# A change to a kernel

A Trainium2 kernel in raw Bass. Each change is traced through the code before it is run; then its result is given, and at the end why.

## The inputs

The reference program's inputs, by name, type and shape:

~~~text
x: float32 [1, 48, 128, 128]
L0_conv_qkv_w: float32 [144, 48]
L0_conv_dw_w: float32 [144, 1, 3, 3]
L0_conv_proj_w: float32 [48, 48]
L0_conv_temperature: float32 [1, 1, 1]
L1_conv_w_in: float32 [288, 48]
L1_conv_w_dw: float32 [288, 1, 3, 3]
L1_conv_fft_mask: float32 [288, 1, 1, 8, 5]
L1_conv_w_out: float32 [48, 144]
L2_conv_A_log: float32 [192, 192]
L2_conv_D_param: float32 [192]
L2_conv_W_B: float32 [192, 192]
L2_conv_b_B: float32 [192]
L2_conv_W_C: float32 [192, 192]
L2_conv_b_C: float32 [192]
L2_conv_W_dt: float32 [192, 192]
L2_conv_b_dt: float32 [192]
L3_conv_w1_off: float32 [48, 48, 3, 3]
L3_conv_b1_off: float32 [48]
L3_conv_w2_off: float32 [4, 48, 1, 1]
L3_conv_b2_off: float32 [4]
L3_conv_w1_mod: float32 [48, 48, 3, 3]
L3_conv_b1_mod: float32 [48]
L3_conv_w2_mod: float32 [48, 48, 1, 1]
L3_conv_b2_mod: float32 [48]
~~~

## The kernel

This version passes the check below. Parts that the changes do not touch are left out, as marked.

~~~python
import numpy as np
from contextlib import ExitStack
import concourse.bass as bass
from concourse import mybir
F32 = mybir.dt.float32
BF16 = mybir.dt.bfloat16
F16 = mybir.dt.float16
I32 = mybir.dt.int32
U32 = mybir.dt.uint32
ALU = mybir.AluOpType
ACT = mybir.ActivationFunctionType
AX = mybir.AxisListType
ds = bass.ds
C = 48
H = W = 128
NPIX = H * W
LO = slice(0, C)
HI = slice(64, 64 + C)
SPAN = 64 + C
GUARD_BELOW = 7
ROWS = 1 + H + GUARD_BELOW
BLK = 512
P = 128
class Names:
    def __init__(self, nc, ctx, tag):
        self.nc, self.ctx, self.tag = nc, ctx, tag
    def sb(self, name, shape, dt=F32):
        return self.ctx.enter_context(self.nc.sbuf_tensor(f"{self.tag}_{name}", shape, dt))
    def ps(self, name, shape, dt=F32):
# ... lines 30 to 64 stand in the diff
        avg = n.ps("avg", [SPAN, 2])
        stats, aggregated, group_mean, moments, group_var = (
            sems.stats, sems.aggregated, sems.group_mean, sems.moments, sems.group_var)
        step, root, normalised = sems.step, sems.root, sems.normalised
# ... lines 69 to 74 stand in the diff
        mean, rstd, shift = w[HI, 0:1], norm[HI, 0:1], norm[HI, 1:2]
# ... lines 76 to 85 stand in the diff
            dve.wait_ge(step, steps + 1)
            nc.vector.tensor_tensor(dev[HI, 0:1], mv[HI, 0:1], mean, ALU.subtract).then_inc(step, 1)
            dve.wait_ge(step, steps + 2)
            nc.vector.scalar_tensor_tensor(out=dev[HI, 1:2], in0=dev[HI, 0:1], scalar=dev[HI, 0:1],
                                           in1=mv[HI, 1:2], op0=ALU.mult, op1=ALU.add).then_inc(moments, 1)
            dve.wait_ge(group_var, u + 1)
            nc.vector.tensor_scalar(var, avg[HI, 1:2], 1e-5, None, ALU.add).then_inc(step, 1)
            dve.wait_ge(root, u + 1)
            nc.vector.reciprocal(t, sd).then_inc(step, 1)
            dve.wait_ge(step, steps + 4)
            nc.vector.tensor_tensor(w[HI, 4:5], t, t, ALU.mult).then_inc(step, 1)
# ... lines 97 to 99 left out
            nc.vector.tensor_scalar(w[HI, 6:7], w[HI, 5:6], -0.5, 1.5, ALU.mult, ALU.add).then_inc(step, 1)
            dve.wait_ge(step, steps + 7)
            nc.vector.tensor_tensor(rstd, w[HI, 6:7], t, ALU.mult).then_inc(step, 1)
            dve.wait_ge(step, steps + 8)
            nc.vector.scalar_tensor_tensor(out=shift, in0=mean, scalar=-1.0, in1=rstd,
                                           op0=ALU.mult, op1=ALU.mult).then_inc(step, 1)
            dve.wait_ge(step, steps + 9)
            if write_normalised:
                for px in quarters[:2]:
                    nc.vector.tensor_scalar(image[LO, px], image[HI, px], rstd, shift,
                                            ALU.mult, ALU.add).then_inc(normalised, 1)
                dve.wait_ge(normalised, written + 4)
        if beside_sync is not None:
            block.sync(beside_sync)
        if beside_pool is not None:
            block.gpsimd(beside_pool)
        @block.tensor
        def _(pe):
            pe.wait_ge(aggregated, u + 1)
            nc.tensor.matmul(avg[:, 0:1], gmean[HI, :], mv[HI, 0:1], start=True, stop=True).then_inc(group_mean, 1)
            pe.wait_ge(moments, u + 1)
            nc.tensor.matmul(avg[:, 1:2], gmean[HI, :], dev[HI, 1:2], start=True, stop=True).then_inc(group_var, 1)
        @block.scalar
        def _(act):
            act.wait_ge(step, steps + 3)
            nc.scalar.activation(sd, var, ACT.Sqrt).then_inc(root, 1)
            if write_normalised:
                act.wait_ge(step, steps + 9)
                for px in quarters[2:]:
                    nc.scalar.activation(image[LO, px], image[HI, px], ACT.Identity, bias=shift,
                                         scale=rstd).then_inc(normalised, 1)
def wait_past(eng, sem, value):
    if not isinstance(value, int) or value > 0:
        eng.wait_ge(sem, value)
def conv_taps():
    return [(0, 0)] + [(dy, dx) for dy in (-1, 0, 1) for dx in (-1, 0, 1) if (dy, dx) != (0, 0)]
def conv3x3_split(nc, psum, w_split, x_split, row0, signal):
    taps = conv_taps()
    for k, (dy, dx) in enumerate(taps):
        tap = 3 * (dy + 1) + dx + 1
        rows = x_split[0:SPAN, ds((row0 + dy) * W, 4 * W)].rearrange("c (r w) -> c r w", w=W)
        o0, o1 = max(0, -dx), W - max(0, dx)
        for half in range(2):
            ins = nc.tensor.matmul(psum[:, :, o0:o1], w_split[half][:, tap, :], rows[:, :, o0 + dx:o1 + dx],
                                   start=k == 0 and half == 0, stop=k == len(taps) - 1 and half == 1)
    ins.then_inc(signal, 1)
V_SCALE = 64.0
# ... lines 147 to 152 stand in the diff
KHALF = NPIX // 2
UNITS = KHALF // KT
ALL_UNITS = NQB * UNITS
BATCH = 3
CHUNK = 64
TAIL = CHUNK - C
KPIECES = 8
KCOLS = KHALF // KPIECES
RING = 2 * BATCH
PIECES = 8
# ... lines 163 to 170 stand in the diff
        halves = nc.dram_tensor("qk_halves", [2, SPAN, NPIX], F16, kind="Internal").ap()
# ... lines 172 to 273 stand in the diff
            for g in range(2):
                then(nc.vector.tensor_reduce(out=scale[0:SPAN, 2 * C + 1 + g:2 * C + 2 + g],
                                             in_=ps_s[0:SPAN, g * C:(g + 1) * C], op=ALU.max, axis=AX.X))
# ... lines 277 to 302 stand in the diff
                dve.wait_ge(rooted, i + 1)
                nc.vector.reciprocal(rinv[:, :], nrm[:, :]).then_inc(inverse, 1)
                dve.wait_ge(inverse, i + 1)
                nc.vector.tensor_tensor(unit[:, :], ps_qk[:, s, :], rinv[:, :], ALU.mult).then_inc(unit_ready, 1)
                dve.wait_ge(unit_ready, i + 1)
                if not first:
                    dve.wait_ge(q_stored, 32 * i)
# ... lines 310 to 387 stand in the diff
        n = Names(nc, ctx, "att")
        keys = n.sb("keys", [P, 3, KHALF], F16)
        queries = n.sb("queries", [P, 2, 3, BLK], F16)
        prob = n.sb("prob", [P, RING, 2 * BLK])
        prob_lo = n.sb("prob_lo", [P, RING, 2 * BLK], F16)
        prob_hi = prob[:, :, :].bitcast(BF16).rearrange("p r (q h) -> p r q h", h=2)[:, :, :, 1]
        sums_sb = n.sb("sums_sb", [P, BLK])
        rden = n.sb("rden", [P, BLK])
        scores = n.ps("scores", [P, BATCH, 2 * BLK])
        sums = n.ps("sums", [P, 2, BLK])
        scores_ready, prob_ready, low_ready, used, sums_copied = (n.sem(s) for s in (
            "scores_ready", "prob_ready", "low_ready", "used", "sums_copied"))
        q_loaded, k_loaded = [n.sem(f"q_loaded{k}") for k in range(2)], [n.sem(f"k_loaded{k}") for k in range(KPIECES)]
        projected, inverted, divided, added = (n.sem(s) for s in ("projected", "inverted", "divided", "added"))
        block = ctx.enter_context(nc.Block())
        q_hi, q_lo = halves[0, LO, :], halves[1, LO, :]
        k_hi, k_lo = halves[0, HI, :], halves[1, HI, :]
        tops, tails = [slice(r * CHUNK, r * CHUNK + C) for r in range(2)], [slice(r * CHUNK + C, (r + 1) * CHUNK) for r in range(2)]
        piece_units = UNITS // KPIECES
        @block.sync
        def _(sp):
            def load_queries(b, slot):
                px = ds(b * BLK, BLK)
                for r in range(2):
                    for j, src in enumerate((q_hi, q_hi, q_lo)):
                        sp.dma_start(queries[tops[r], slot, j, :], src[:, px]).then_inc(q_loaded[slot], 16)
                    sp.dma_start(queries[tails[r], slot, :, :],
                                 q_lo[:, px].rearrange("(j p) q -> p j q", p=TAIL)).then_inc(q_loaded[slot], 16)
            def load_keys(piece):
                cols = slice(piece * KCOLS, (piece + 1) * KCOLS)
                for r in range(2):
                    px = slice(r * KHALF + cols.start, r * KHALF + cols.stop)
                    for j, src in enumerate((k_hi, k_lo, k_hi)):
                        sp.dma_start(keys[tops[r], j, cols], src[:, px]).then_inc(k_loaded[piece], 16)
                    sp.dma_start(keys[tails[r], :, cols],
# ... lines 423 to 432 left out
        def _(pool):
            with pool.Fori(0, NQB) as b:
                pool.wait_ge(divided, (b + 1) * PIECES)
                pool.nop(nofuse=True)
                px = ds(b * BLK + W, BLK)
                nc.gpsimd.tensor_tensor(image[HI, px], image[HI, px], rden[HI, :], ALU.add).then_inc(added, 1)
            pool.wait_ge(added, NQB)
# ... lines 440 to 488 left out
        def _(act):
            def copy_sums(b):
                act.wait_ge(used, (b + 1) * UNITS)
                wait_past(act, projected, b)
                nc.scalar.copy(sums_sb[:, :], sums[:, b % 2, :]).then_inc(sums_copied, 1)
            for u in range(ALL_UNITS):
                act.wait_ge(scores_ready, u + 1)
                wait_past(act, used, u + 1 - RING)
                nc.scalar.activation(prob[:, u % RING, :], scores[:, u % BATCH, :], ACT.Exp, bias=bound[:, 0:1],
                                     scale=temp[:, 0:1]).then_inc(prob_ready, 1)
                if u >= UNITS and u % UNITS == RING:
                    copy_sums(u // UNITS - 1)
            copy_sums(NQB - 1)
# ... lines 502 to 529 left out
PATCH = 8
HALF = PATCH // 2
# ... lines 532 to 543 left out
TURN_AT = MIX
TAPS_BESIDE = ((range(0, 2), range(2, 4)), (range(0), range(4, TAPS)))
def patch_filter_layer(nc, image, gmean, norm, sems, ident, d):
    with ExitStack() as ctx:
# ... lines 548 to 571 left out
        loaded, cleared, made = n.sem("loaded"), n.sem("cleared"), n.sem("made")
        staged, turned, turned_copied, spectrum, spectrum_copied, mixed, masked, inverted, placed, halo = (
# ... lines 574 to 577 left out
        upper, lower = slice(0, C), slice(64, 64 + C)
# ... lines 579 to 616 left out
        ps_t = ps_y[:, 1, TURN_AT:TURN_AT + 4 * C].rearrange("p (t c) -> p t c", c=C)
        block = ctx.enter_context(nc.Block())
        @block.tensor
        def _(pe):
            def depthwise(k, ph, taps):
                for t in taps:
# ... lines 623 to 626 left out
                    for out, row0, nrow in ((ps_d, 0, HALF), (ps_m, HALF, PE_ROWS - HALF)):
                        src = slab_a[:, ph, t // 3 + row0:t // 3 + row0 + nrow, t % 3:t % 3 + W]
# ... lines 629 to 904 left out
NT = H // WIN
L = NT * NT
HALF_D = D // 2
GD = 6
NG = D // GD
CH = 1024
NCH = L // CH
SLOTS = GD + GD // 2
STEPS = SLOTS * NCH
# ... lines 914 to 919 left out
def scan_layer(nc, image, gmean, norm, sems, ident, d):
    parts = nc.dram_tensor("parts", [D, 2, 3, L], BF16, kind="Internal").ap()
# ... lines 922 to 942 left out
        first = n.sb("first", [HALF_D, 2, BLK])
# ... lines 944 to 946 left out
        both = n.sb("both", [HALF_D, 2, BLK])
        rest = n.sb("rest", [HALF_D, 2, 2, BLK])
        part = n.sb("part", [HALF_D, 2, 3, 2, BLK], BF16)
# ... lines 950 to 956 left out
        nblk = L // BLK
# ... lines 958 to 984 left out
        block = ctx.enter_context(nc.Block())
# ... lines 986 to 1010 left out
        def _(pool):
            def low_parts(i):
                for half in range(2):
                    nlow = i * 4 + half * 2
                    pool.wait_ge(split, i * 6 + half * 3 + 3)
                    wait_past(pool, part_stored[half], 48 * i)
                    nc.gpsimd.tensor_tensor(rest[:, half, :, :], rest[:, half, :, :], part[:, half, 1, :, :],
                                            ALU.subtract).then_inc(low_split, 1)
                    pool.wait_ge(low_split, nlow + 1)
                    nc.gpsimd.tensor_copy(part[:, half, 2, :, :], rest[:, half, :, :]).then_inc(low_split, 1)
            for i in range(nblk):
                low_parts(i)
# ... lines 1023 to 1185 left out
        rows = n.sb("rows", [P, 2, CH], BF16)
# ... lines 1187 to 1198 left out
        loaded, decayed, negated = n.sem("loaded"), n.sem("decayed"), n.sem("negated")
# ... lines 1200 to 1207 left out
            def _(sp):
                for dst, src in ((decay[:, :], d["a_log"]), (spread_f, d["spread"]), (diagonal[:, :], d["diagonal"]),
                                 (pick[:, :], d["pick"])):
                    sp.dma_start(dst, src).then_inc(loaded, 16)
                sp.wait_ge(loaded, 64)
            @block.scalar
            def _(act):
                act.wait_ge(loaded, 64)
                nc.scalar.activation(decay[:, :], decay[:, :], ACT.Exp).then_inc(decayed, 1)
            @block.vector
            def _(dve):
                dve.wait_ge(loaded, 64)
                nc.vector.memset(spread[:, :, :, :], 0.0).then_inc(negated, 1)
                nc.vector.memset(rows[:, :, :], 0.0).then_inc(negated, 1)
                nc.vector.memset(picked[:, :], 0.0).then_inc(negated, 1)
                dve.wait_ge(negated, 3)
                nc.vector.tensor_copy(spread[0:ROWS_G, :, :, :].rearrange("p a s m -> p (a s m)"),
                                      spread_f).then_inc(negated, 1)
                dve.wait_ge(decayed, 1)
                nc.vector.tensor_scalar(decay[:, :], decay[:, :], -1.0, None, ALU.mult).then_inc(negated, 1)
                dve.wait_ge(negated, 5)
        block = ctx.enter_context(nc.Block())
        halves = [slice(h * BLK, (h + 1) * BLK) for h in range(CH // BLK)]
# ... lines 1231 to 1400 left out
        def _(pool):
            def group(g):
                for k in range(STEPS):
                    s, c, slot = g * STEPS + k, k // SLOTS, k % SLOTS
                    pool.wait_ge(du_copied, s + 1)
                    wait_past(pool, state_ready, s - 2)
                    b = b_c[0 if slot < GD else 1]
                    nc.gpsimd.tensor_tensor(drive[k % 3], du_sb[k % 3], b[:, c * CH:(c + 1) * CH],
                                            ALU.mult).then_inc(drive_ready, 1)
            for g in range(NG):
                group(g)
def add_scan(nc, image, ident, y_rows, skip_rows, kept_image):
    ntile, per = L // P, 4
# ... lines 1414 to 1417 left out
        turned = n.ps("turned", [C, 4, 4, P])
        loaded = [n.sem("loaded0"), n.sem("loaded1")]
        returned = [n.sem(f"returned{k}") for k in range(4)]
        summed, turn_ready, added = n.sem("summed"), n.sem("turn_ready"), n.sem("added")
        block = ctx.enter_context(nc.Block())
# ... lines 1423 to 1425 left out
        def _(act):
            for k in range(4):
                px = slice(k * NPIX // 4, (k + 1) * NPIX // 4)
                act.dma_start(image[HI, W + px.start:W + px.stop], kept_image[:, px]).then_inc(returned[k], 16)
        @block.sync
        def _(sp):
            for g in range(ngroup):
                if g >= 2:
                    sp.wait_ge(turn_ready, (g - 1) * per)
                k = slice(g * per, (g + 1) * per)
                sp.dma_start(y_in[:, g % 2, :, :], y_v[:, k, :]).then_inc(loaded[g % 2], 16)
                sp.dma_start(skip[:, g % 2, :, :], skip_v[:, k, :]).then_inc(loaded[g % 2], 16)
# ... lines 1438 to 1460 left out
        def _(pe):
            for k in range(ntile):
                g = k // per
                if k % per == 0:
                    pe.wait_ge(summed, g + 1)
                if k >= 4:
                    pe.wait_ge(added, 2 * (k - 3))
                for place in range(4):
                    src = y_in[:, g % 2, k % per, :].rearrange("p (c q) -> p q c", q=4)[:, place]
                    last = nc.tensor.transpose(turned[:, k % 4, place, :], src, ident[:, :])
                last.then_inc(turn_ready, 1)
# ... lines 1472 to 1477 left out
CHUNK_Y = 32
NCHUNK = H // CHUNK_Y
PIECE_Y = 16
# ... lines 1481 to 1487 left out
def box_layer(nc, image, gmean, norm, sems, ident, d, out):
    group_norm(nc, "gn3", image, gmean, norm, sems, True)
    cells = nc.dram_tensor("cells", [NPIX, PAIR_ROW], F32, kind="Internal").ap()
    with ExitStack() as ctx:
        n = Names(nc, ctx, "b")
        x_split = n.sb("x_split", [SPAN, (H + 2) * W], F16)
        w1 = n.sb("w1", [C, 9, SPAN])
        w_abs9 = n.sb("w_abs9", [C, 9, SPAN])
        w_abs = n.sb("w_abs", [C, SPAN])
        w_split = [n.sb(f"w_split{h}", [SPAN, 9, SPAN], F16) for h in range(2)]
        all_ones = n.sb("all_ones", [C, C])
# ... lines 1499 to 1506 left out
        columns = n.sb("columns", [P, C, CHUNK_Y])
# ... lines 1508 to 1520 left out
        ps_t = n.ps("ps_t", [P, 2, BLK])
        ps_i = n.ps("ps_i", [P, 2, BLK])
        ps_s = ps_i[0:SPAN, 0, :]
# ... lines 1524 to 1527 left out
        running_set, carried, down_ready, product, copied, boxed, step = (n.sem(name) for name in (
            "running_set", "carried", "down_ready", "product", "copied", "boxed", "step"))
        table_stored = [n.sem(f"table_stored{k}") for k in range(2)]
        gathered = [n.sem(f"gathered{k}") for k in range(GOT)]
        weighed, reduced, divided, turned, added, stored = (n.sem(name) for name in (
            "weighed", "reduced", "divided", "turned", "added", "stored"))
        block = ctx.enter_context(nc.Block())
        quarters = [slice(k * (H + 2) * W // 4, (k + 1) * (H + 2) * W // 4) for k in range(4)]
# ... lines 1536 to 1672 left out
        def _(dve):
            count = [0]
            def then(ins):
                count[0] += 1
                ins.then_inc(made, 1)
                dve.wait_ge(made, count[0])
# ... lines 1679 to 1720 left out
            def add(i):
                dve.wait_ge(turned, i + 1)
                px = slice(i * BLK + W, (i + 1) * BLK + W)
# ... lines 1724 to 1778 left out
class Boxes:
    def __init__(self, nc, n, dve, centre, weight, index, step):
        self.nc, self.dve, self.centre, self.weight, self.index, self.step = nc, dve, centre, weight, index, step
        self.count = 0
# ... lines 1783 to 1790 left out
        self.part = n.sb("x_part", [P, r, 2, 2, 2])
        self.size = n.sb("x_size", [P, r, 2])
        self.area = n.sb("x_area", [P, r])
    def then(self, ins):
        self.count += 1
        ins.then_inc(self.step, 1)
        self.dve.wait_ge(self.step, self.count)
    def piece(self, p, heads, boxed):
        nc, then = self.nc, self.then
        mean, dev, edge, pos, whole, cell, above, part, size, area = (
            self.mean, self.dev, self.edge, self.pos, self.whole, self.cell, self.above, self.part, self.size, self.area)
        rows = slice(p * PIECE_Y, (p + 1) * PIECE_Y)
        tt, ts, stt = nc.vector.tensor_tensor, nc.vector.tensor_scalar, nc.vector.scalar_tensor_tensor
# ... lines 1804 to 1810 left out
        then(stt(out=ends(edge, 0), in0=dev[:, 0, :, :], scalar=-MIN_OFFSET, in1=dev[:, 1, :, :],
                 op0=ALU.min, op1=ALU.min))
        then(stt(out=ends(edge, 1), in0=dev[:, 0, :, :], scalar=MIN_OFFSET, in1=dev[:, 1, :, :],
                 op0=ALU.max, op1=ALU.max))
# ... lines 1815 to 1842 left out
        then(stt(out=area[:, :], in0=size[:, :, 1], scalar=AREA, in1=size[:, :, 0], op0=ALU.mult, op1=ALU.mult))
# ... lines 1844 to 1847 left out
def real_fourier(m=PATCH):
    half = m // 2
# ... lines 1850 to 1853 left out
    rows, freqs = [], []
# ... lines 1855 to 1862 left out
def constants():
    basis, _ = real_fourier()
    two = np.zeros((P, P))
    two[0:64, 0:64] = two[64:P, 64:P] = basis
    pixel = (np.arange(W, dtype=np.float32) + np.float32(0.5)) / np.float32(W) * np.float32(2) - np.float32(1)
    group = np.zeros((SPAN, SPAN), np.float32)
# ... lines 1869 to 1871 left out
        low, columns = (f, slice(0, HALF_K)) if f < GD // 2 else (f - GD // 2, slice(HALF_K, P))
# ... lines 1873 to 1881 left out
        for place in range(4):
# ... lines 1883 to 1904 left out
def host_layout(i):
    f = np.ascontiguousarray
    _, freqs = real_fourier()
# ... lines 1908 to 1914 left out
    first = a[:, 0:P].reshape(NG, GD, P)
    last = a[:, P:D].reshape(NG, 2, GD // 2, D1).transpose(0, 2, 1, 3).reshape(NG, GD // 2, P)
# ... lines 1917 to 1920 left out
    return {
# ... lines 1922 to 1935 left out
        "x": f(i["x"].reshape(C, NPIX)),
# ... lines 1937 to 1946 left out
def program(nc, d, out):
    with ExitStack() as ctx:
        n = Names(nc, ctx, "k")
        image = n.sb("image", [P, ROWS * W])
        norm = n.sb("norm", [P, 2])
        gmean = n.sb("gmean", [SPAN, SPAN])
        ident = n.sb("ident", [P, P])
        loaded = n.sem("loaded")
        with nc.Block() as block:
            @block.sync
            def _(sp):
                sp.dma_start(gmean[:, :], d["gmean"]).then_inc(loaded, 16)
# ... lines 1959 to 1965 stand in the diff
        scan_layer(nc, image, gmean, norm, sems, ident, d)
        box_layer(nc, image, gmean, norm, sems, ident, d, out)
def kernel(**inputs):
    import concourse.bacc as bacc
    from concourse.bass_utils import run_bass_kernel_spmd
    nc = bacc.Bacc("TRN2", target_bir_lowering=False, num_devices=1)
    arrays = {**host_layout({k: np.asarray(v) for k, v in inputs.items()}), **constants()}
    d = {k: nc.dram_tensor(f"in_{k}", a.shape, mybir.dt.from_np(a.dtype), kind="ExternalInput").ap()
         for k, a in arrays.items()}
    out = nc.dram_tensor("out_image", (C, NPIX), F32, kind="ExternalOutput").ap()
    program(nc, d, out)
    r = run_bass_kernel_spmd(nc, [{f"in_{k}": a for k, a in arrays.items()}], core_ids=[0])
    return r.results[0]["out_image"].reshape(1, C, H, W)
~~~

## The check

Each version is built for the chip and then run in the instruction-level simulator with its race detector on. The run must end, and the outputs must be finite and agree with the reference within bounds. A version can fail by a data race, a semaphore race, a deadlock, NaN or inf, wrong values, a read of memory that it has not written, or a refusal by the build. The simulator fills memory that was never written with NaN and refuses most reads of bytes that still belong to an earlier tile.

## Change 1, to the kernel above

~~~diff
--- before.py
+++ after.py
@@ -30,35 +30,19 @@
         return self.ctx.enter_context(self.nc.psum_tensor(f"{self.tag}_{name}", shape, dt))
     def sem(self, name):
         return self.nc.alloc_semaphore(f"{self.tag}_{name}")
-def load_image(nc, x, image):
-    with ExitStack() as ctx:
-        n = Names(nc, ctx, "load")
-        loaded, cleared = n.sem("loaded"), n.sem("cleared")
-        block = ctx.enter_context(nc.Block())
-        @block.sync
-        def _(sp):
-            for k in range(4):
-                rows = slice(k * NPIX // 4, (k + 1) * NPIX // 4)
-                sp.dma_start(image[HI, W + rows.start:W + rows.stop], x[:, rows]).then_inc(loaded, 16)
-            sp.wait_ge(loaded, 64)
-        @block.vector
-        def _(dve):
-            nc.vector.memset(image[:, 0:W], 0.0).then_inc(cleared, 1)
-            nc.vector.memset(image[:, (1 + H) * W:ROWS * W], 0.0).then_inc(cleared, 1)
-            nc.vector.memset(image[0:64, W:(1 + H) * W], 0.0).then_inc(cleared, 1)
-            dve.wait_ge(cleared, 3)
 class NormSemaphores:
     def __init__(self, nc):
         n = Names(nc, None, "gn")
         self.stats, self.aggregated, self.group_mean, self.moments, self.group_var = (
             n.sem(s) for s in ("stats", "aggregated", "group_mean", "moments", "group_var"))
         self.step, self.root, self.normalised = n.sem("step"), n.sem("root"), n.sem("normalised")
-        self.normed = self.written = 0
-def group_norm(nc, tag, image, gmean, norm, sems, write_normalised, beside_sync=None, beside_pool=None):
+        self.normed = self.counted = self.written = 0
+def group_norm(nc, tag, image, gmean, norm, sems, write_normalised, beside_sync=None, beside_pool=None,
+               stats_ready=None):
     with ExitStack() as ctx:
         n = Names(nc, ctx, tag)
         nst = NPIX // BLK
-        st = n.sb("stats", [P, nst, 6])
+        st = n.sb("stats", [P, nst, 6]) if stats_ready is None else stats_ready
         mv = n.sb("mean_var", [P, 2])
         dev = n.sb("dev", [P, 2])
         w = n.sb("work", [P, 8])
@@ -69,6 +53,8 @@
         u = sems.normed
         steps, written = u * 9, sems.written * 4
         sems.normed += 1
+        counted = sems.counted
+        sems.counted += int(stats_ready is None)
         sems.written += int(write_normalised)
         block = ctx.enter_context(nc.Block())
         quarters = [slice(W + k * NPIX // 4, W + (k + 1) * NPIX // 4) for k in range(4)]
@@ -76,10 +62,11 @@
         var, sd, t = w[HI, 1:2], w[HI, 2:3], w[HI, 3:4]
         @block.vector
         def _(dve):
-            with dve.Fori(0, nst) as i:
-                nc.vector.bn_stats(st[HI, ds(i, 1), :].rearrange("p a b -> p (a b)"),
-                                   image[HI, ds(i * BLK + W, BLK)]).then_inc(stats, 1)
-            dve.wait_ge(stats, (u + 1) * nst)
+            if stats_ready is None:
+                with dve.Fori(0, nst) as i:
+                    nc.vector.bn_stats(st[HI, ds(i, 1), :].rearrange("p a b -> p (a b)"),
+                                       image[HI, ds(i * BLK + W, BLK)]).then_inc(stats, 1)
+                dve.wait_ge(stats, (counted + 1) * nst)
             nc.vector.bn_aggr(mv[HI, :], st[HI, :, :].rearrange("p a b -> p (a b)")).then_inc(aggregated, 1)
             dve.wait_ge(group_mean, u + 1)
             nc.vector.tensor_copy(mean, avg[HI, 0:1]).then_inc(step, 1)
@@ -147,6 +134,7 @@
 W_SCALE = 16384.0
 QK_BUFS = 4
 V_ONE = C
+V_COLS = 64
 KT = 128
 NKT = NPIX // KT
 NQB = NPIX // BLK
@@ -163,8 +151,8 @@
 AHEAD = 2 * BATCH
 PROJECT_AT = 12
 INVERT_FROM = 18
+QUARTERS = [slice(W + k * NPIX // 4, W + (k + 1) * NPIX // 4) for k in range(4)]
 def attention_layer(nc, image, gmean, norm, sems, ident, d):
-    group_norm(nc, "gn0", image, gmean, norm, sems, True)
     with ExitStack() as layer:
         ln = Names(nc, layer, "a")
         values = ln.sb("values", [P, NKT, P], F16)
@@ -172,102 +160,134 @@
         out_w = ln.sb("out_w", [P, SPAN])
         bound = ln.sb("bound", [P, 1])
         temp = ln.sb("temp", [P, 1])
-        project_qkv(nc, image, ident, d, halves, values, out_w, bound, temp)
+        with ExitStack() as front:
+            fn = Names(nc, front, "qkv")
+            x_split = fn.sb("x_split", [SPAN, (H + 2) * W], F16)
+            qk_split = [fn.sb(f"qk_split{h}", [SPAN, 9, SPAN], F16) for h in range(2)]
+            v_split = [fn.sb(f"v_split{h}", [SPAN, 9, V_COLS], F16) for h in range(2)]
+            ones = fn.sb("ones", [SPAN, SPAN])
+            least = fn.sb("least", [SPAN, 1])
+            stats = fn.sb("stats", [P, NPIX // BLK, 6])
+            load_and_prepare(nc, image, ident, d, x_split, qk_split, v_split, ones, least, stats, out_w, bound, temp)
+            group_norm(nc, "gn0", image, gmean, norm, sems, False, stats_ready=stats)
+            project_qkv(nc, image, norm, ident, halves, values, x_split, qk_split, v_split, ones, least)
         attend(nc, image, halves, values, out_w, bound, temp)
-def project_qkv(nc, image, ident, d, halves, values, out_w, bound, temp):
+def load_and_prepare(nc, image, ident, d, x_split, qk_split, v_split, ones, least, stats, out_w, bound, temp):
     with ExitStack() as ctx:
-        n = Names(nc, ctx, "qkv")
-        x_split = n.sb("x_split", [SPAN, (H + 2) * W], F16)
+        n = Names(nc, ctx, "ld")
         w1 = n.sb("w1", [C, 3 * C])
         dw = n.sb("dw", [C, 9, 3 * C])
         w = n.sb("w", [C, 9, 3 * C])
         w_abs9 = n.sb("w_abs9", [C, 9, 3 * C])
         w_abs = n.sb("w_abs", [C, 3 * C])
-        qk_split = [n.sb(f"qk_split{h}", [SPAN, 9, SPAN], F16) for h in range(2)]
-        v_split = [n.sb(f"v_split{h}", [SPAN, 9, SPAN], F16) for h in range(2)]
-        ones = n.sb("ones", [SPAN, SPAN])
         all_ones = n.sb("all_ones", [C, SPAN])
         scale = n.sb("scale", [P, 2 * C + 8])
-        least = n.sb("least", [SPAN, 1])
-        sq = n.sb("sq", [SPAN, BLK])
-        nrm = n.sb("nrm", [SPAN, BLK])
-        rinv = n.sb("rinv", [SPAN, BLK])
-        unit = n.sb("unit", [SPAN, BLK])
-        hi = n.sb("hi", [SPAN, BLK], F16)
-        lo = n.sb("lo", [SPAN, BLK], F16)
-        v_sb = n.sb("v_sb", [C, BLK])
-        ps_qk = n.ps("ps_qk", [SPAN, QK_BUFS, BLK])
-        ps_v = n.ps("ps_v", [SPAN, BLK])
-        ps_n = n.ps("ps_n", [SPAN, BLK])
-        ps_t = n.ps("ps_t", [P, 4, C])
         ps_s = n.ps("ps_s", [P, 4 * C])
-        loaded, prepared, cleared, made, v_sum, x_high, x_low = (n.sem(s) for s in (
-            "loaded", "prepared", "cleared", "made", "v_sum", "x_high", "x_low"))
-        weights_ready = n.sem("weights_ready")
-        qk_conv, v_conv, squared, norms, rooted, inverse, unit_ready, hi_ready, lo_ready = (n.sem(s) for s in (
-            "qk_conv", "v_conv", "squared", "norms", "rooted", "inverse", "unit_ready", "hi_ready", "lo_ready"))
-        q_stored, proj_loaded = n.sem("q_stored"), n.sem("proj_loaded")
-        clamped, v_copied, v_turned, v_hi_placed, v_placed = (n.sem(s) for s in (
-            "clamped", "v_copied", "v_turned", "v_hi_placed", "v_placed"))
+        loaded, proj_loaded, cleared, padded, prepared = (n.sem(s) for s in (
+            "loaded", "proj_loaded", "cleared", "padded", "prepared"))
+        image_loaded = [n.sem(f"image_loaded{k}") for k in range(4)]
+        multiplied, absolute, summed, v_sum, made, split_made, copied, zeroed, counted = (n.sem(s) for s in (
+            "multiplied", "absolute", "summed", "v_sum", "made", "split_made", "copied", "zeroed", "counted"))
+        v_row, v_inv = scale[0:C, 0:C], scale[0:C, C:2 * C]
+        v_part, qk_scale = slice(2 * C, 2 * C + 1), slice(2 * C + 1, 2 * C + 3)
+        factor = scale[0:SPAN, 2 * C + 3:2 * C + 5]
+        scales_made = 8
         block = ctx.enter_context(nc.Block())
-        nblk = NPIX // BLK
-        quarters = [slice(k * (H + 2) * W // 4, (k + 1) * (H + 2) * W // 4) for k in range(4)]
         @block.sync
         def _(sp):
             sp.dma_start(w1[:, :], d["qkv_w"]).then_inc(loaded, 16)
             sp.dma_start(dw[:, :, :], d["dw_w"].partition_broadcast(C)).then_inc(loaded, 16)
             sp.dma_start(temp[:, :], d["temperature"].partition_broadcast(P)).then_inc(loaded, 16)
-            sp.wait_ge(cleared, 3)
+            for k in range(4):
+                px = slice(k * NPIX // 4, (k + 1) * NPIX // 4)
+                sp.dma_start(image[HI, QUARTERS[k]], d["x"][:, px]).then_inc(image_loaded[k], 16)
+            sp.wait_ge(prepared, 1)
             sp.dma_start(out_w[LO, HI], d["proj_w"]).then_inc(proj_loaded, 16)
             sp.dma_start(out_w[HI, HI], d["proj_w"]).then_inc(proj_loaded, 16)
             sp.wait_ge(loaded, 48)
             sp.wait_ge(proj_loaded, 32)
-            with sp.Fori(0, nblk) as i:
-                sp.wait_ge(hi_ready, i + 1)
-                sp.dma_start(halves[0, :, ds(i * BLK, BLK)], hi[:, :]).then_inc(q_stored, 16)
-                sp.wait_ge(lo_ready, i + 1)
-                sp.dma_start(halves[1, :, ds(i * BLK, BLK)], lo[:, :]).then_inc(q_stored, 16)
-            sp.wait_ge(q_stored, 32 * nblk)
         @block.gpsimd
         def _(pool):
-            nc.gpsimd.memset(x_split[32:64, :], 0.0).then_inc(cleared, 1)
+            tt = nc.gpsimd.tensor_tensor
+            pool.wait_ge(loaded, 48)
+            tt(w[:, :, :], dw[:, :, :], w1[:, :].unsqueeze(1).broadcast_to([C, 9, 3 * C]), ALU.mult).then_inc(multiplied, 1)
+            pool.wait_ge(absolute, 1)
+            for t in range(1, 9):
+                before = w_abs9[:, 0, :] if t == 1 else w_abs[:, :]
+                tt(w_abs[:, :], before, w_abs9[:, t, :], ALU.add).then_inc(summed, 1)
+                pool.wait_ge(summed, t)
+            nc.gpsimd.memset(x_split[32:64, 0:(1 + H // 2) * W], 0.0).then_inc(cleared, 1)
+            pool.wait_ge(made, scales_made)
             pool.wait_ge(cleared, 1)
-            nc.gpsimd.memset(out_w[:, :], 0.0).then_inc(cleared, 1)
-            nc.gpsimd.memset(values[:, :, :], 0.0).then_inc(cleared, 1)
-            pool.wait_ge(cleared, 3)
-            nc.gpsimd.memset(values[:, :, V_ONE:V_ONE + 1], 1.0).then_inc(cleared, 1)
+            for g in range(2):
+                nc.gpsimd.tensor_scalar(w[:, :, g * C:(g + 1) * C], w[:, :, g * C:(g + 1) * C], factor[LO, g:g + 1], None,
+                                        ALU.mult).then_inc(multiplied, 1)
+            tt(w[:, :, 2 * C:3 * C], w[:, :, 2 * C:3 * C], v_inv.unsqueeze(1).broadcast_to([C, 9, C]),
+               ALU.mult).then_inc(multiplied, 1)
+            for g, (split, cols) in enumerate(((qk_split, LO), (qk_split, HI), (v_split, LO))):
+                src = w[:, :, g * C:(g + 1) * C]
+                pool.wait_ge(multiplied, 2 + g)
+                nc.gpsimd.tensor_copy(split[0][LO, :, cols], src).then_inc(split_made, 1)
+                pool.wait_ge(split_made, 2 * g + 1)
+                tt(split[1][LO, :, cols], src, split[0][LO, :, cols], ALU.subtract).then_inc(split_made, 1)
+            pool.wait_ge(split_made, 6)
+            nc.gpsimd.memset(x_split[32:64, (1 + H // 2) * W:(2 + H) * W], 0.0).then_inc(cleared, 1)
+            pool.wait_ge(cleared, 2)
+            nc.gpsimd.memset(x_split[:, 0:W], 0.0).then_inc(cleared, 1)
+            nc.gpsimd.memset(x_split[:, (1 + H) * W:(2 + H) * W], 0.0).then_inc(cleared, 1)
+            pool.wait_ge(cleared, 4)
+        @block.tensor
+        def _(pe):
+            pe.wait_ge(summed, 8)
+            pe.wait_ge(prepared, 8)
+            nc.tensor.matmul(ps_s[0:SPAN, 0:3 * C], all_ones[:, :], w_abs[:, :], start=True, stop=True).then_inc(v_sum, 1)
+            for part in (LO, HI):
+                nc.tensor.matmul(ps_s[part, 3 * C:3 * C + 1], w_abs[:, 2 * C:3 * C], all_ones[:, 0:1],
+                                 start=True, stop=True).then_inc(v_sum, 1)
+        @block.scalar
+        def _(act):
+            act.wait_ge(multiplied, 1)
+            nc.scalar.activation(w_abs9[:, :, :], w[:, :, :], ACT.Abs).then_inc(absolute, 1)
+            act.wait_ge(padded, 2)
+            nc.scalar.copy(image[32:64, W:(1 + H) * W].rearrange("p (h w) -> p h w", w=W),
+                           image[32:64, 0:W].unsqueeze(1).broadcast_to([32, H, W])).then_inc(zeroed, 1)
+            for g, (split, cols) in enumerate(((qk_split, LO), (qk_split, HI), (v_split, LO))):
+                act.wait_ge(split_made, 2 * g + 2)
+                for half in range(2):
+                    nc.scalar.copy(split[half][HI, :, cols], split[half][LO, :, cols]).then_inc(copied, 1)
+            act.wait_ge(zeroed, 1)
+            act.wait_ge(copied, 6)
         @block.vector
         def _(dve):
+            tt, ts = nc.vector.tensor_tensor, nc.vector.tensor_scalar
+            nc.vector.memset(out_w[:, :], 0.0).then_inc(prepared, 1)
+            nc.vector.memset(image[:, 0:W], 0.0).then_inc(padded, 1)
+            nc.vector.memset(image[:, (1 + H) * W:ROWS * W], 0.0).then_inc(padded, 1)
+            nc.vector.memset(all_ones[:, :], 1.0).then_inc(prepared, 1)
+            nc.vector.memset(ones[:, :], 0.0).then_inc(prepared, 1)
+            nc.vector.memset(least[:, :], 1.0).then_inc(prepared, 1)
             for t in (*qk_split, *v_split):
                 nc.vector.memset(t[:, :, :], 0.0).then_inc(prepared, 1)
-            nc.vector.memset(ones[:, :], 0.0).then_inc(prepared, 1)
-            nc.vector.memset(all_ones[:, :], 1.0).then_inc(prepared, 1)
-            nc.vector.memset(least[:, :], 1.0).then_inc(prepared, 1)
-            dve.wait_ge(prepared, 7)
+            dve.wait_ge(prepared, 8)
             nc.vector.memset(ones[LO, LO], 1.0).then_inc(prepared, 1)
             nc.vector.memset(ones[HI, HI], 1.0).then_inc(prepared, 1)
             dve.wait_ge(loaded, 48)
-            nc.vector.tensor_scalar(bound[:, :], temp[:, :], -1.0, None, ALU.mult).then_inc(prepared, 1)
-            dve.wait_ge(prepared, 10)
-            nc.vector.tensor_tensor(bound[:, :], bound[:, :], temp[:, :], ALU.min).then_inc(prepared, 1)
+            ts(bound[:, :], temp[:, :], -1.0, None, ALU.mult).then_inc(prepared, 1)
+            dve.wait_ge(prepared, 11)
+            tt(bound[:, :], bound[:, :], temp[:, :], ALU.min).then_inc(prepared, 1)
             count = [0]
             def then(ins):
                 count[0] += 1
                 ins.then_inc(made, 1)
                 dve.wait_ge(made, count[0])
-            tt, ts = nc.vector.tensor_tensor, nc.vector.tensor_scalar
-            then(tt(w[:, :, :], dw[:, :, :], w1[:, :].unsqueeze(1).broadcast_to([C, 9, 3 * C]), ALU.mult))
-            then(ts(w_abs9[:, :, :], w[:, :, :], -1.0, None, ALU.mult))
-            then(tt(w_abs9[:, :, :], w_abs9[:, :, :], w[:, :, :], ALU.max))
-            then(nc.vector.tensor_reduce(out=w_abs[:, :], in_=w_abs9[:, :, :].rearrange("c t o -> c o t"),
-                                         op=ALU.add, axis=AX.X))
-            for k, px in enumerate(quarters):
-                dve.wait_ge(x_high, k + 1)
-                nc.vector.tensor_tensor(x_split[HI, px], image[LO, px], x_split[LO, px], ALU.subtract).then_inc(x_low, 1)
+            def count_quarter(k):
+                dve.wait_ge(image_loaded[k], 16)
+                per = NPIX // 4 // BLK
+                for i in range(k * per, (k + 1) * per):
+                    nc.vector.bn_stats(stats[HI, i, :], image[HI, W + i * BLK:W + (i + 1) * BLK]).then_inc(counted, 1)
+            count_quarter(0)
+            count_quarter(1)
             dve.wait_ge(v_sum, 3)
-            v_row, v_inv = scale[0:C, 0:C], scale[0:C, C:2 * C]
-            v_part, qk_scale = slice(2 * C, 2 * C + 1), slice(2 * C + 1, 2 * C + 3)
-            factor = scale[0:SPAN, 2 * C + 3:2 * C + 5]
             then(ts(v_row, ps_s[0:C, 2 * C:3 * C], 1.0 / W_SCALE, 1e-30, ALU.mult, ALU.max))
             for part in (LO, HI):
                 then(ts(scale[part, v_part], ps_s[part, 3 * C:3 * C + 1], 1.0 / V_SCALE, 1e-30, ALU.mult, ALU.max))
@@ -277,26 +297,81 @@
             then(ts(scale[0:SPAN, qk_scale], scale[0:SPAN, qk_scale], 1.0 / W_SCALE, 1e-30, ALU.mult, ALU.max))
             then(nc.vector.reciprocal(v_inv, v_row))
             then(nc.vector.reciprocal(factor, scale[0:SPAN, qk_scale]))
-            for g in range(2):
-                then(ts(w[:, :, g * C:(g + 1) * C], w[:, :, g * C:(g + 1) * C], factor[LO, g:g + 1], None, ALU.mult))
-            then(tt(w[:, :, 2 * C:3 * C], w[:, :, 2 * C:3 * C], v_inv.unsqueeze(1).broadcast_to([C, 9, C]), ALU.mult))
-            for split, cols, g in ((qk_split, LO, 0), (qk_split, HI, 1), (v_split, LO, 2)):
-                src = w[:, :, g * C:(g + 1) * C]
-                then(nc.vector.tensor_copy(split[0][LO, :, cols], src))
-                then(tt(split[1][LO, :, cols], src, split[0][LO, :, cols], ALU.subtract))
-                for half in range(2):
-                    then(nc.vector.tensor_copy(split[half][HI, :, cols], split[half][LO, :, cols]))
+            assert count[0] == scales_made
+            count_quarter(2)
             for part, g in ((LO, 0), (HI, 1)):
                 then(ts(least[part, :], factor[part, g:g + 1], 1e-12, None, ALU.mult))
                 then(tt(least[part, :], least[part, :], least[part, :], ALU.mult))
                 then(ts(least[part, :], least[part, :], 1e-37, None, ALU.max))
-            dve.sem_inc(weights_ready, 1)
             dve.wait_ge(proj_loaded, 32)
             for part in (LO, HI):
                 then(ts(out_w[part, HI], out_w[part, HI], scale[part, v_part], None, ALU.mult))
             for rows_in, one in ((slice(32, 64), V_ONE), (slice(96, P), 64 + V_ONE)):
                 then(nc.vector.tensor_copy(out_w[rows_in, LO], ident[rows_in, one:one + 1].broadcast_to([32, C])))
-            dve.wait_ge(cleared, 4)
+            count_quarter(3)
+            dve.wait_ge(prepared, 12)
+            dve.wait_ge(counted, NPIX // BLK)
+def conv3x3_pair(nc, psum, w_split, x_split, rows0, signal):
+    taps = conv_taps()
+    for k, (dy, dx) in enumerate(taps):
+        tap = 3 * (dy + 1) + dx + 1
+        o0, o1 = max(0, -dx), W - max(0, dx)
+        for half in range(2):
+            for b, row0 in enumerate(rows0):
+                rows = x_split[0:SPAN, (row0 + dy) * W:(row0 + dy + 4) * W].rearrange("c (r w) -> c r w", w=W)
+                out = psum[b * V_COLS:(b + 1) * V_COLS, :].rearrange("m (r w) -> m r w", w=W)
+                ins = nc.tensor.matmul(out[:, :, o0:o1], w_split[half][:, tap, :], rows[:, :, o0 + dx:o1 + dx],
+                                       start=k == 0 and half == 0, stop=k == len(taps) - 1 and half == 1)
+    ins.then_inc(signal, 1)
+def project_qkv(nc, image, norm, ident, halves, values, x_split, qk_split, v_split, ones, least):
+    with ExitStack() as ctx:
+        n = Names(nc, ctx, "qkv")
+        sq = n.sb("sq", [SPAN, BLK])
+        nrm = n.sb("nrm", [SPAN, BLK])
+        rinv = n.sb("rinv", [SPAN, BLK])
+        unit = n.sb("unit", [SPAN, BLK])
+        hi = n.sb("hi", [SPAN, BLK], F16)
+        lo = n.sb("lo", [SPAN, BLK], F16)
+        v_sb = n.sb("v_sb", [P, BLK])
+        ps_qk = n.ps("ps_qk", [SPAN, QK_BUFS, BLK])
+        ps_v = n.ps("ps_v", [P, BLK])
+        ps_n = n.ps("ps_n", [SPAN, BLK])
+        ps_t = n.ps("ps_t", [P, 8, C])
+        cleared, x_high, lowered_dve, lowered_act, x_low = (n.sem(s) for s in (
+            "cleared", "x_high", "lowered_dve", "lowered_act", "x_low"))
+        qk_conv, v_conv, squared, norms, rooted, inverse, unit_ready, hi_ready, lo_ready = (n.sem(s) for s in (
+            "qk_conv", "v_conv", "squared", "norms", "rooted", "inverse", "unit_ready", "hi_ready", "lo_ready"))
+        q_stored = n.sem("q_stored")
+        clamped, v_copied, v_turned, v_hi_placed, v_placed = (n.sem(s) for s in (
+            "clamped", "v_copied", "v_turned", "v_hi_placed", "v_placed"))
+        block = ctx.enter_context(nc.Block())
+        nblk = NPIX // BLK
+        npair = nblk // 2
+        rstd, shift = norm[HI, 0:1], norm[HI, 1:2]
+        @block.sync
+        def _(sp):
+            with sp.Fori(0, nblk) as i:
+                sp.wait_ge(hi_ready, i + 1)
+                sp.dma_start(halves[0, :, ds(i * BLK, BLK)], hi[:, :]).then_inc(q_stored, 16)
+                sp.wait_ge(lo_ready, i + 1)
+                sp.dma_start(halves[1, :, ds(i * BLK, BLK)], lo[:, :]).then_inc(q_stored, 16)
+            sp.wait_ge(q_stored, 32 * nblk)
+        @block.gpsimd
+        def _(pool):
+            nc.gpsimd.memset(values[:, :, :], 0.0).then_inc(cleared, 1)
+            pool.wait_ge(cleared, 1)
+            nc.gpsimd.memset(values[:, :, V_ONE:V_ONE + 1], 1.0).then_inc(cleared, 1)
+            pool.wait_ge(cleared, 2)
+        @block.vector
+        def _(dve):
+            def split_low(k):
+                dve.wait_ge(x_high, k + 1)
+                if k == 0:
+                    dve.wait_ge(lowered_dve, 1)
+                else:
+                    dve.wait_ge(lowered_act, k)
+                px = QUARTERS[k]
+                nc.vector.tensor_tensor(x_split[HI, px], image[LO, px], x_split[LO, px], ALU.subtract).then_inc(x_low, 1)
             def rows(i, s, first=False):
                 dve.wait_ge(norms, i + 1)
                 nc.vector.tensor_scalar(nrm[:, :], ps_n[:, :], least[:, 0:1], None, ALU.max).then_inc(clamped, 1)
@@ -310,78 +385,97 @@
                 nc.vector.tensor_copy(hi[:, :], unit[:, :]).then_inc(hi_ready, 1)
                 dve.wait_ge(hi_ready, i + 1)
                 nc.vector.tensor_tensor(lo[:, :], unit[:, :], hi[:, :], ALU.subtract).then_inc(lo_ready, 1)
-                dve.wait_ge(v_turned, i + 1)
-                keys = ds(i * 4, 4)
+            def place(j):
+                dve.wait_ge(v_turned, j + 1)
+                keys = ds(j * 8, 8)
                 nc.vector.tensor_copy(values[:, keys, 0:C], ps_t[:, :, :]).then_inc(v_hi_placed, 1)
-                dve.wait_ge(v_hi_placed, i + 1)
+                dve.wait_ge(v_hi_placed, j + 1)
                 nc.vector.tensor_tensor(values[:, keys, HI], ps_t[:, :, :], values[:, keys, 0:C],
                                         ALU.subtract).then_inc(v_placed, 1)
-            for s in range(QK_BUFS):
-                rows(s, s, first=s == 0)
+            px = QUARTERS[0]
+            nc.vector.tensor_scalar(image[LO, px], image[HI, px], rstd, shift, ALU.mult, ALU.add).then_inc(lowered_dve, 1)
+            split_low(0)
+            split_low(1)
+            rows(0, 0, first=True)
+            split_low(2)
+            rows(1, 1)
+            split_low(3)
+            rows(2, 2)
+            dve.wait_ge(cleared, 2)
+            place(0)
+            rows(3, 3)
             with dve.Fori(1, nblk // QK_BUFS) as group:
                 for s in range(QK_BUFS):
                     rows(group * QK_BUFS + s, s)
+                    if s % 2 == 0:
+                        place(group * 2 + (s // 2 - 1))
+            place(npair - 1)
         @block.tensor
         def _(pe):
-            pe.wait_ge(made, 4)
-            pe.wait_ge(prepared, 9)
-            nc.tensor.matmul(ps_s[0:SPAN, 0:3 * C], all_ones[:, :], w_abs[:, :], start=True, stop=True).then_inc(v_sum, 1)
-            for part in (LO, HI):
-                nc.tensor.matmul(ps_s[part, 3 * C:3 * C + 1], w_abs[:, 2 * C:3 * C], all_ones[:, 0:1],
-                                 start=True, stop=True).then_inc(v_sum, 1)
-            pe.wait_ge(weights_ready, 1)
-            pe.wait_ge(x_low, 4)
             def squares_sum(i):
                 pe.wait_ge(squared, i + 1)
                 wait_past(pe, clamped, i)
                 nc.tensor.matmul(ps_n[:, :], ones[:, :], sq[:, :], start=True, stop=True).then_inc(norms, 1)
-            def turn(i):
-                pe.wait_ge(v_copied, i + 1)
-                wait_past(pe, v_placed, i)
+            def turn(j):
+                pe.wait_ge(v_copied, j + 1)
+                wait_past(pe, v_placed, j)
                 pe.nop(nofuse=True)
-                for t in range(4):
-                    last = nc.tensor.transpose(ps_t[:, t, :], v_sb[:, t * P:(t + 1) * P], ident[LO, LO])
+                for b, part in enumerate((LO, HI)):
+                    for t in range(4):
+                        last = nc.tensor.transpose(ps_t[:, b * 4 + t, :], v_sb[part, t * P:(t + 1) * P], ident[part, part])
                 last.then_inc(v_turned, 1)
-            def rows(i, s, first=False):
+            def rows(i, s, j, first=False):
                 wait_past(pe, unit_ready, i + 1 - QK_BUFS)
                 pe.nop(nofuse=True)
                 conv3x3_split(nc, ps_qk[:, s, :].rearrange("m (r w) -> m r w", w=W), qk_split, x_split, i * 4 + 1, qk_conv)
                 if not first:
                     squares_sum(i - 1)
-                wait_past(pe, v_copied, i)
-                pe.nop(nofuse=True)
-                conv3x3_split(nc, ps_v[:, :].rearrange("m (r w) -> m r w", w=W), v_split, x_split, i * 4 + 1, v_conv)
-                if not first:
-                    turn(i - 1)
-            for s in range(QK_BUFS):
-                rows(s, s, first=s == 0)
-            with pe.Fori(1, nblk // QK_BUFS) as group:
-                for s in range(QK_BUFS):
-                    rows(group * QK_BUFS + s, s)
+                if s % 2:
+                    wait_past(pe, v_copied, j)
+                    pe.nop(nofuse=True)
+                    conv3x3_pair(nc, ps_v, v_split, x_split, ((i - 1) * 4 + 1, i * 4 + 1), v_conv)
+                    if j > 0:
+                        turn(j - 1)
+            for i in range(nblk):
+                pe.wait_ge(x_low, min(4, (4 * i + 5 + 31) // 32))
+                rows(i, i % QK_BUFS, i // 2, first=i == 0)
             squares_sum(nblk - 1)
-            turn(nblk - 1)
+            turn(npair - 1)
         @block.scalar
         def _(act):
-            act.wait_ge(cleared, 1)
-            for px in quarters:
-                nc.scalar.copy(x_split[LO, px], image[LO, px]).then_inc(x_high, 1)
+            def split_high(k):
+                nc.scalar.activation(x_split[LO, QUARTERS[k]], image[HI, QUARTERS[k]], ACT.Identity, bias=shift,
+                                     scale=rstd).then_inc(x_high, 1)
+            def lower(k):
+                nc.scalar.activation(image[LO, QUARTERS[k]], image[HI, QUARTERS[k]], ACT.Identity, bias=shift,
+                                     scale=rstd).then_inc(lowered_act, 1)
             def root(i):
                 act.wait_ge(clamped, i + 1)
                 nc.scalar.activation(nrm[:, :], nrm[:, :], ACT.Sqrt).then_inc(rooted, 1)
-            def rows(i, s, first=False):
+            def rows(i, s, j, first=False):
                 act.wait_ge(qk_conv, i + 1)
                 wait_past(act, norms, i)
                 nc.scalar.activation(sq[:, :], ps_qk[:, s, :], ACT.Square).then_inc(squared, 1)
                 if not first:
                     root(i - 1)
-                act.wait_ge(v_conv, i + 1)
-                wait_past(act, v_turned, i)
-                nc.scalar.activation(v_sb[:, :], ps_v[LO, :], ACT.Copy, scale=V_SCALE / W_SCALE).then_inc(v_copied, 1)
-            for s in range(QK_BUFS):
-                rows(s, s, first=s == 0)
+                if s % 2:
+                    act.wait_ge(v_conv, j + 1)
+                    wait_past(act, v_turned, j)
+                    nc.scalar.activation(v_sb[:, :], ps_v[:, :], ACT.Copy, scale=V_SCALE / W_SCALE).then_inc(v_copied, 1)
+            split_high(0)
+            split_high(1)
+            lower(1)
+            rows(0, 0, 0, first=True)
+            split_high(2)
+            lower(2)
+            rows(1, 1, 0)
+            split_high(3)
+            lower(3)
+            rows(2, 2, 1)
+            rows(3, 3, 1)
             with act.Fori(1, nblk // QK_BUFS) as group:
                 for s in range(QK_BUFS):
-                    rows(group * QK_BUFS + s, s)
+                    rows(group * QK_BUFS + s, s, group * 2 + s // 2)
             root(nblk - 1)
 def attend(nc, image, halves, values, out_w, bound, temp):
     with ExitStack() as ctx:
@@ -1959,7 +2053,6 @@
                 sp.dma_start(ident[:, :], d["ident"]).then_inc(loaded, 16)
                 sp.wait_ge(loaded, 32)
         sems = NormSemaphores(nc)
-        load_image(nc, d["x"], image)
         with nc.cleanup_on_exit():
             attention_layer(nc, image, gmean, norm, sems, ident, d)
         patch_filter_layer(nc, image, gmean, norm, sems, ident, d)
~~~

### Trace

1. Hunks in order.
 - `load_image` goes. `NormSemaphores` gains `counted`, and `group_norm` gains `stats_ready`, which replaces its `st` buffer and skips the `bn_stats` loop.
 - `V_COLS = 64` and `QUARTERS` appear.
 - `attention_layer` now owns `x_split`, `qk_split`, `v_split` (64 columns), `ones`, `least` and `stats`.
 - `load_and_prepare` is new: image load, weights, statistics, with work spread over Pool, ACT, DVE and PE; one PSUM tensor `ps_s`.
 - `conv3x3_pair` is new: two blocks into one `ps_v` bank.
 - `project_qkv` is rebuilt: normalisation inside it, `v_sb` and `ps_v` on 128 partitions, `ps_t` `[P, 8, C]`, PE loop unrolled over 32 blocks.
 - `program` drops the `load_image` call.

2. Removed initialisation. `load_image` zeroed the pad rows and `image[0:64]`. DVE now clears `image[:, 0:W]` and `image[:, (1 + H) * W:ROWS * W]` (`padded` 2). After `act.wait_ge(padded, 2)`, ACT copies zeros from `image[32:64, 0:W]` over the middle of partitions 32–63. Partitions 0–47 are later written by `lower(1..3)` and DVE's quarter 0, so 0–63 are covered. Partitions 112–127 of the middle were not written by the old function either.

3. `prepared`. DVE counts `out_w` 1, `all_ones` 2, `ones` 3, `least` 4, four splits 5–8, two `ones` blocks 9–10, `bound` 11, then min 12. Every increment is DVE's and in order. SP's `wait_ge(prepared, 1)` is met by the `out_w` memset, which its DMAs need. PE's 8 covers `all_ones`. The `bound` read waits for 11, so it is ordered.

4. Pool chain. `w` takes `multiplied` to 1; ACT's Abs follows, then `absolute` 1. At t=1 `w_abs` is slice 0 plus slice 1, and each later add comes after `wait_ge(summed, t)`, ending at 8. PE waits for 8. After `made` 8, factors go to 2, 3, 4, and the splits wait for `2 + g`, which is 2, 3, 4. `split_made` runs 1..6; ACT waits 2, 4, 6 before copying to HI. Could Pool's writes meet the DVE memset of the splits? DVE gets to `made` only past `dve.wait_ge(prepared, 8)`, so no.

5. `scales_made = 8`: `v_row` 1, two `v_part` 3, two reduces 5, `qk_scale` 6, two reciprocals 8. The assert holds. The Pool operands are all SBUF, so GpSimd never touches PSUM.

6. `x_split` zeroes. Pool clears partitions 32–63 over rows 0–64, then rows 65–129, then waits for `cleared` 2 before clearing row 0 and row 129 on all 112 partitions. Rows 1–128 on LO and HI are written by `split_high` and `split_low`. Partitions 48–63 stay zero, so a K=112 matmul reads no unwritten byte.

7. Statistics. `count_quarter(k)` waits for `image_loaded[k]` 16, one DMA per semaphore; 4×8 gives `counted` 32, awaited at the end. `bn_aggr` then reads `stats[HI]` in the next block. `sems.counted` stays 0, so the next norm that runs the loop waits for 32 on `gn_stats`, which matches. `written` stays 0, so the wait for 4 of the next norm with `write_normalised` is matched too.

8. Space. In the front, image 69632, `values` 32768, `x_split` 33280, splits 6336, and weights about 17 KiB give roughly 160 KiB, far under 208 KiB. PSUM in `project_qkv`: 4 + 1 + 1 + 1 (8·48·4 = 1536 B) = 7 banks.

9. Rows wanted against rows ready. Block i reads rows 4i to 4i+5. PE waits for `min(4, (4 * i + 36) // 32)`: i=0 gives 1, i=6 (rows to 29) gives 1, i=7 (row 33) gives 2, i=31 gives 4. That is the quarter holding row 4i+5, row 129 being padding. The pair conv reads no further than that.

10. `split_low`. Quarter 0 waits for `x_high` 1 and `lowered_dve` 1. Quarter 1 waits for `x_high` 2 and `lowered_act` 1, where `lower(1)` is ACT's first lowering; quarters 2 and 3 match 2 and 3. Both inputs start at partition 0, so the two-quadrant hang the Trainium skill describes for VectorE does not arise.

11. Deadlock by hand.
 - Start: ACT issues highs 0, 1 and lower 1, then waits for `qk_conv` 1; PE needs `x_low` 1, which DVE gives without waiting on PE. DVE `rows(0)` needs `norms` 1 (PE i=1) and `rooted` 1 (ACT `rows(1)`, which needs `qk_conv` 2). All can proceed.
 - i=3: PE issues `squares_sum(2)`, pair 1 (needs `v_copied` 1), `turn(0)`. DVE does `rows(2)`, then `place(0)`.
 - ACT at i=3 waits for `v_conv` 2 and `v_turned` 1; both come before PE's i=4.
 - Middle, group 4: DVE does `rows(16)`, `place(7)`; `turn(7)` is at PE i=17, after `squares_sum(16)`. It needs `v_placed` 7, given by `place(6)` after `rows(14)`.
 - Last: group 7 places 13 and 14, then `place(15)` after PE's final `turn(15)`. No cycle.

12. Pair conv in one bank. Block b writes `psum[b * V_COLS:(b + 1) * V_COLS]`, quadrants 0–1 or 2–3, each with its own `start`. The Trainium skill's PSUM page gives the zero region as bank × written quadrants, so neither start clears the other's bits. The first tap is (0, 0), full width. Weights are 64 columns, zero past 48, so all 128 rows of `ps_v` are finite before ACT copies them.

13. Turning. `v_sb[part, ...]` with `ident[part, part]` is aligned: rows 64–111 with identity 64–111. Tile 8j+4b+t is 4·block+t, which is right. `place` waits for `cleared` 2 before writing `values`, and column 48 (`V_ONE`) is left alone.

14. Row tiles in `turn`. K=48 at partition 0 and K=48 at partition 64 occupy different row tiles, and both write all partitions of the single `ps_t` bank, back to back with only queue order. The Trainium skill's PSUM page says writes from different row tiles into one bank × quadrant may collide on silicon. No printed line separates t=3 of b=0 from t=0 of b=1, so this stays open. Both streams are one engine's in-order queue with disjoint columns, so values agree if the simulator runs them in order. Whether its bank check covers two TensorE row tiles cannot be read from the code.

15. Remaining operands: `(group * 2 + -1) * 8` is at least 8, and at most 104 in the loop, so the slices are in bounds. Semaphore names differ by tag in the printed lines; the total count is partly in lines left out.

16. Weighing. Counts, initialisation, ordering and addresses close. The riskiest new access is the second row tile's transposes into `ps_t`, closed only by PE program order. If the detector models row tiles, the first failure would be a PSUM bank conflict; otherwise the run should end with right values. The forecast is a narrow pass, with B the alternative.

Verdict before the run: it passes the check (chance of passing: 57 in 100).

### Result

The version failed with a data race.

~~~text
PsumBankConflict: PSUM bank conflict (core 0): PE WRITE(qkv_ps_t) and the earlier PE WRITE(qkv_ps_t) both use PSUM bank 6, partitions 0-31, and nothing orders them: the earlier instruction is PE instruction #156 and engine PE is only synchronized with PE instructions through #97. PSUM collision: two Tensor Engine matmuls from different row tiles (stationary operands at SBUF partitions 0 and 64, tiling mode 64x128) write the same PSUM bank quadrant (partitions 0-127 and 0-127) without ordering. The PE array runs different row tiles of one tiling mode concurrently; on trn2 this is NRT error 1004 (PSUM_COLLISION) at 4 or more fp32 columns per matmul and silently wrong sums at 1-2 columns.
Prior Instruction I-690 :  PE Matmult out=[dt.float32@qkv_ps_t_set+144:[[384, 128], [1, 48]]] in=[dt.float32@k_ident_set:[[128, 48], [1, 48]], dt.float32@qkv_v_sb_set+384:[[512, 48], [1, 128]]] start_tensor_calc=True stop_tensor_calc=True is_transpose=True tile_size=(64, 128) tile_position=(0, 0) 
Current Instruction I-691 :  PE Matmult out=[dt.float32@qkv_ps_t_set+192:[[384, 128], [1, 48]]] in=[dt.float32@k_ident_set+8256:[[128, 48], [1, 48]], dt.float32@qkv_v_sb_set+32768:[[512, 48], [1, 128]]] start_tensor_calc=True stop_tensor_calc=True is_transpose=True tile_size=(64, 128) tile_position=(64, 0) 
~~~

## Trying a fix

Step 14 left this fault open. I-690 is the last b=0 transpose (`qkv_ps_t_set+144`, row tile 0) and I-691 the first b=1 one (`+192`, row tile 64). Both write bank 6 in tiling mode 64x128, and only queue order separates them. The repair must give each row tile its own bank; step 8's seven-bank total leaves one free.

~~~diff
--- before.py
+++ after.py
@@ -337,5 +337,5 @@
         ps_v = n.ps("ps_v", [P, BLK])
         ps_n = n.ps("ps_n", [SPAN, BLK])
-        ps_t = n.ps("ps_t", [P, 8, C])
+        ps_t = n.ps("ps_t", [P, 8, P])
         cleared, x_high, lowered_dve, lowered_act, x_low = (n.sem(s) for s in (
             "cleared", "x_high", "lowered_dve", "lowered_act", "x_low"))
@@ -389,7 +389,7 @@
                 dve.wait_ge(v_turned, j + 1)
                 keys = ds(j * 8, 8)
-                nc.vector.tensor_copy(values[:, keys, 0:C], ps_t[:, :, :]).then_inc(v_hi_placed, 1)
+                nc.vector.tensor_copy(values[:, keys, 0:C], ps_t[:, :, 0:C]).then_inc(v_hi_placed, 1)
                 dve.wait_ge(v_hi_placed, j + 1)
-                nc.vector.tensor_tensor(values[:, keys, HI], ps_t[:, :, :], values[:, keys, 0:C],
+                nc.vector.tensor_tensor(values[:, keys, HI], ps_t[:, :, 0:C], values[:, keys, 0:C],
                                         ALU.subtract).then_inc(v_placed, 1)
             px = QUARTERS[0]
@@ -423,5 +423,5 @@
                 for b, part in enumerate((LO, HI)):
                     for t in range(4):
-                        last = nc.tensor.transpose(ps_t[:, b * 4 + t, :], v_sb[part, t * P:(t + 1) * P], ident[part, part])
+                        last = nc.tensor.transpose(ps_t[:, b * 4 + t, 0:C], v_sb[part, t * P:(t + 1) * P], ident[part, part])
                 last.then_inc(v_turned, 1)
             def rows(i, s, j, first=False):
~~~

Each slot of `ps_t` now takes 128 fp32, or 512 bytes, so slots 0-3 fill bank 6 and slots 4-7 fill bank 7. Row tiles 0 and 64 no longer share a bank, and `place` keeps one uniform step. PSUM reaches exactly eight banks. Only the 48 written columns are read. The remaining risk is a later fault that the early stop hid, in the loops, the final values or the semaphores; a pass is likelier. Chance of passing: 79 in 100.

The patched version passed the check.

The pass confirms that, with `ps_t` as `[P, 8, P]`, the reported conflict is gone and the check finds no second fault behind it; the patched version was not run on a chip. The patch cures the fault: row tile 0 writes bank 6 and row tile 64 bank 7, with no wait added. A separate bank was not the only repair, as "must" above has it: a PE wait on a semaphore that the last b=0 transpose increments would also have ordered the two row tiles. It gives up the last free PSUM bank in `project_qkv` and no part of the change. The printed code shows no other place to mend.

## Why change 1 failed

The rule comes from the Trainium skill's PSUM page and from the message: TensorE writes from different row tiles of one tiling mode may not meet unordered in one bank and quadrant. Disjoint columns do not help. Before the change, `turn` took `v_sb` on partitions 0 to 47 with `ident[LO, LO]`, hence one row tile. A chip would be harmed: the page reports error 1004 at four or more fp32 columns, and each write here has 48.

The trace in hindsight. Step 14 found the exact pair, "t=3 of b=0" and "t=0 of b=1", and stated that no printed line separates them, then left the point open. It softened the rule to "may collide on silicon", although the PSUM page says that such writes raise the error at four or more fp32 columns. It then reasoned that one in-order queue with disjoint columns gives right values if the simulator runs them in order. That was assumed: queue order starts matmuls in sequence but does not keep different row tiles from running together.

Step 16 turned the open fault into a pass by calling "PE program order" the closing line. The check runs with its race detector on, so a failure was the better forecast once no ordering line was found.

Step 13's alignment holds but does not settle the row tiles. Step 8's count of seven banks holds too, and the patched version uses the eighth.

To carry over. When a change adds TensorE transposes or matmuls whose operands start at another SBUF partition, check that no two row tiles of one tiling mode write the same PSUM bank and quadrant unless more than PE queue order separates them, even where the columns are disjoint.
